# FP4 rounding of the hidden activations in the feed-forward tail: one subtraction goes from the Vector engine to GpSimd, with new semaphores, Pool order and Vector interleaving

A Trainium2 kernel in raw Bass, reviewed for correctness before it was run.

## The reference

~~~python
import numpy as np
import jax
import jax.numpy as jnp
def _softmax(x, axis=-1):
    return jax.nn.softmax(x, axis=axis)
def _gelu(x):
    return jax.nn.gelu(x, approximate=True)
def _silu(x):
    return jax.nn.silu(x)
def _sigmoid(x):
    return jax.nn.sigmoid(x)
def _layernorm(x, axis=-1, eps=1e-05):
    m = jnp.mean(x, axis=axis, keepdims=True)
    v = jnp.var(x, axis=axis, keepdims=True)
    return (x - m) / jnp.sqrt(v + eps)
def _scatter_add(tgt, idx, src, axis=0):
    return tgt.at[idx].add(src)
def _segment_sum(src, seg, n):
    return jax.ops.segment_sum(src, seg, n)
kernel_name = 'mk_seq_preln_d1_jaxref_r8_5925ab'
def setup_inputs(seed: int=0):
    np.random.seed(seed)
    _w = jnp.asarray
    def _L0_attn_setup():
        import jax, jax.numpy as jnp
        import numpy as np
        DIM = 128
        HEADS = 16
        DIM_HEAD = 64
        INNER = HEADS * DIM_HEAD
        key = jax.random.key(seed)
        kx, kqkv, kwo, kbo = jax.random.split(key, 4)
        x = jax.random.normal(kx, (4, 256, DIM), dtype=jnp.float32)
        w_qkv = jax.random.normal(kqkv, (DIM, 3 * INNER), dtype=jnp.float32) * (1.0 / np.sqrt(DIM))
        w_out = jax.random.normal(kwo, (INNER, DIM), dtype=jnp.float32) * (1.0 / np.sqrt(INNER))
        b_out = jax.random.normal(kbo, (DIM,), dtype=jnp.float32) * 0.01
        return {'x': x, 'w_qkv': w_qkv, 'w_out': w_out, 'b_out': b_out}
    _L0_attn_in = _L0_attn_setup()
    def _L0_ffn_setup():
        import jax, jax.numpy as jnp
        import numpy as np
        BLOCK = 16
        _GRID = jnp.array([0.0, 0.5, 1.0, 1.5, 2.0, 3.0, 4.0, 6.0], dtype=jnp.float32)
        _MID = jnp.array([0.25, 0.75, 1.25, 1.75, 2.5, 3.5, 5.0], dtype=jnp.float32)
        def fp4_quant_dequant(x):
            shape = x.shape
            xb = x.reshape(shape[:-1] + (shape[-1] // BLOCK, BLOCK))
            scale = jnp.max(jnp.abs(xb), axis=-1, keepdims=True) / 6.0
            scale = jnp.maximum(scale, jnp.float32(1e-12))
            xn = xb / scale
            idx = jnp.searchsorted(_MID, jnp.abs(xn))
            q = _GRID[idx] * jnp.sign(xn) * scale
            return q.reshape(shape)
        def fp4_linear(x, w):
            xq = fp4_quant_dequant(x)
            wq = fp4_quant_dequant(w)
            return jnp.einsum('bsk,nk->bsn', xq, wq)
        key = jax.random.key(seed)
        k1, k2, k3, k4 = jax.random.split(key, 4)
        H, I = (128, 352)
        x = jax.random.normal(k1, (4, 512, H), dtype=jnp.float32)
        w_gate = jax.random.normal(k2, (I, H), dtype=jnp.float32) * 0.02
        w_up = jax.random.normal(k3, (I, H), dtype=jnp.float32) * 0.02
        w_down = jax.random.normal(k4, (H, I), dtype=jnp.float32) * 0.02
        return {'x': x, 'w_gate': w_gate, 'w_up': w_up, 'w_down': w_down}
    _L0_ffn_in = _L0_ffn_setup()
    _d = {'L0_attn_x': _L0_attn_in['x'], 'L0_attn_w_qkv': _L0_attn_in['w_qkv'], 'L0_attn_w_out': _L0_attn_in['w_out'], 'L0_attn_b_out': _L0_attn_in['b_out'], 'L0_ffn_w_gate': _L0_ffn_in['w_gate'], 'L0_ffn_w_up': _L0_ffn_in['w_up'], 'L0_ffn_w_down': _L0_ffn_in['w_down']}
    _x0 = _d['L0_attn_x']
    _d['L0_attn_x'] = jax.random.normal(jax.random.fold_in(jax.random.key(seed), 1), (1, 2048, 128), dtype=_x0.dtype)
    del _x0
    return _d
def reference(L0_attn_x, L0_attn_w_qkv, L0_attn_w_out, L0_attn_b_out, L0_ffn_w_gate, L0_ffn_w_up, L0_ffn_w_down):
    def _L0_attn_ref(x, w_qkv, w_out, b_out):
        import jax, jax.numpy as jnp
        import numpy as np
        DIM = 128
        HEADS = 16
        DIM_HEAD = 64
        INNER = HEADS * DIM_HEAD
        b, n, _ = x.shape
        scale = 1.0 / np.sqrt(DIM_HEAD)
        qkv = x @ w_qkv
        q, k, v = jnp.split(qkv, 3, axis=-1)
        reshape = lambda z: z.reshape(b, n, HEADS, DIM_HEAD).transpose(0, 2, 1, 3)
        q, k, v = (reshape(q), reshape(k), reshape(v))
        sim = jnp.einsum('bhid,bhjd->bhij', q, k) * scale
        attn = jax.nn.softmax(sim, axis=-1)
        out = jnp.einsum('bhij,bhjd->bhid', attn, v)
        out = out.transpose(0, 2, 1, 3).reshape(b, n, INNER)
        return out @ w_out + b_out
    def _L0_ffn_ref(x, w_gate, w_up, w_down):
        import jax, jax.numpy as jnp
        import numpy as np
        BLOCK = 16
        _GRID = jnp.array([0.0, 0.5, 1.0, 1.5, 2.0, 3.0, 4.0, 6.0], dtype=jnp.float32)
        _MID = jnp.array([0.25, 0.75, 1.25, 1.75, 2.5, 3.5, 5.0], dtype=jnp.float32)
        def fp4_quant_dequant(x):
            shape = x.shape
            xb = x.reshape(shape[:-1] + (shape[-1] // BLOCK, BLOCK))
            scale = jnp.max(jnp.abs(xb), axis=-1, keepdims=True) / 6.0
            scale = jnp.maximum(scale, jnp.float32(1e-12))
            xn = xb / scale
            idx = jnp.searchsorted(_MID, jnp.abs(xn))
            q = _GRID[idx] * jnp.sign(xn) * scale
            return q.reshape(shape)
        def fp4_linear(x, w):
            xq = fp4_quant_dequant(x)
            wq = fp4_quant_dequant(w)
            return jnp.einsum('bsk,nk->bsn', xq, wq)
        gate = fp4_linear(x, w_gate)
        y = fp4_linear(x, w_up)
        h = jax.nn.silu(gate) * y
        return fp4_linear(h, w_down)
    x = L0_attn_x
    x = x + _L0_attn_ref(_layernorm(x, axis=-1), L0_attn_w_qkv, L0_attn_w_out, L0_attn_b_out)
    x = x + _L0_ffn_ref(_layernorm(x, axis=-1), L0_ffn_w_gate, L0_ffn_w_up, L0_ffn_w_down)
    return x
_drawn_inputs = setup_inputs
def setup_inputs(seed=0):
    import zlib
    import numpy as np
    out = dict(_drawn_inputs(seed))
    spreads = {}
    factors = {'L0_attn_b_out': 5.528,
     'L0_ffn_w_gate': 5.535,
     'L0_ffn_w_up': 5.282,
     'L0_ffn_w_down': 5.296}
    for name, (base, spread) in spreads.items():
        noise = np.random.default_rng([zlib.crc32(name.encode()), seed]).standard_normal(out[name].shape)
        drawn = base * np.exp(spread * noise) if base else spread * noise
        out[name] = jnp.asarray(drawn.astype(out[name].dtype))
    for name, factor in factors.items():
        out[name] = (out[name] * factor).astype(out[name].dtype)
    return out
~~~

## The kernel before

This version passed the check below.

Parts that the change does not touch are left out, as marked.

~~~python
from contextlib import ExitStack
import numpy as np
import concourse.bass as bass
from concourse import mybir
F32 = mybir.dt.float32
F32R = mybir.dt.float32r
BF16 = mybir.dt.bfloat16
I32 = mybir.dt.int32
ACT = mybir.ActivationFunctionType
ALU = mybir.AluOpType
AX = mybir.AxisListType
P = 128
N = 2048
DIM = 128
HEADS = 16
DH = 64
FF = 352
BLOCK = 16
EPS = 1e-5
SCALE = DH ** -0.5
PAIRS = HEADS // 2
QC = 512
CHUNKS = N // QC
TQ = QC // P
STEPS = N // P
BODY = 2 * CHUNKS
UNITS = PAIRS * CHUNKS
ITERS = UNITS // BODY
HALF = QC // 2
GROUPS_MX = CHUNKS // 2
ITEMS = GROUPS_MX * TQ
MAX_STEPS = 2 * ITEMS
AHEAD = 4
MAX_LAND = 128
SLOTS = 2 * ITEMS
LOWEST = -3.0e38
P_BUFS = 4
Q_BUFS = 4
POOL_TILES = 13
POOL_ADDS = POOL_TILES - 1
DVE_ADDS = STEPS - POOL_TILES - 1
K_AT, RAW_AT, DEN_AT, Q_AT, PROJ_AT, V_AT = 1, 3, 5, 9, 11, (13, 15)
MISC_AT = {K_AT: "K", RAW_AT: "raw", DEN_AT: "den", Q_AT: "Q", PROJ_AT: "proj", V_AT[0]: "V0", V_AT[1]: "V1"}
INVERT_AT = {DEN_AT: (0, 1), DEN_AT + 1: (2,), DEN_AT + 2: (3,)}
BACK = 2
V_TILES = TQ // 2
START = 1
ZEROED = 3
WEIGHTS_AT = {6: {RAW_AT: "gate", V_AT[0]: "up"}, 7: {RAW_AT: "down"}}
PRO_KQ = CHUNKS + 2
FF_TILES = [(0, 128), (128, 128), (256, 96)]
GROUPS = N // (TQ * P)
PRO_MM = ([("Q", 0), ("T", 0), ("T", 1), ("raw", 0), ("raw", 1), ("K", 0), ("K", 1), ("T", 2), ("T", 3), ("max", 0), ("max", 1),
           ("K", 2), ("K", 3), ("Q", 1)]
          + [step for s in range(2, MAX_STEPS + 2) for step in (("max", s), ("V", s - 2))] + [("max", s) for s in range(MAX_STEPS + 2, MAX_STEPS + AHEAD)])
PRO_BANK = {("Q", 0): 0, ("K", 0): 1, ("K", 1): 2, ("K", 2): 3, ("K", 3): 0, ("Q", 1): 1, ("raw", 0): 4, ("raw", 1): 5,
            ("T", 0): 6, ("T", 1): 7, ("T", 2): 6, ("T", 3): 7, ("V", 0): 2, ("V", 1): 3, ("V", 2): 0, ("V", 3): 2}
PRO_MADE = [step for step in PRO_MM if step[0] in ("Q", "K", "raw")]
PRO_HI = [step for step in PRO_MM if step[0] in ("Q", "K")]
TILE_DONE = {MAX_STEPS - 2 * (TQ - 1 - t): t for t in range(TQ)}
PRO_NEED = {0: ("K", 1), MAX_STEPS // 2: ("K", 3), MAX_STEPS: ("Q", 1)}
PRO_DVE = ([("T", 0), ("T", 1), ("lo", ("Q", 0)), ("lo", ("K", 0)), ("lo", ("K", 1)), ("T", 2), ("T", 3),
            ("max", 1), ("lo", ("K", 2)), ("max", 2), ("lo", ("K", 3)), ("max", 3), ("lo", ("Q", 1))]
           + [step for s in range(4, MAX_STEPS + AHEAD) for step in [("max", s)] + ([("neg", TILE_DONE[s])] if s in TILE_DONE else [])])
PRO_LO = [n for what, n in PRO_DVE if what == "lo"]
PRO_AFTER = {("K", 0): ("Q", 0), ("K", 3): ("Q", 0), ("Q", 1): ("K", 0), ("V", 0): ("K", 1), ("V", 1): ("K", 2), ("V", 2): ("K", 3)}
XHAT_DVE = N // P // 2
WX = 6 * DIM + FF
QUANTS = [("w", 0), ("x", 0), ("x", 1), ("x", 2), ("x", 3), ("h", 0), ("h", 1), ("h", 2), ("h", 3)]
EARLY = 4
PE_ORDER = ([("T", 0), ("T", 1), ("gu", 0), ("gu", 1), ("proj", 0), ("T", 2)] + [("gu", k) for k in range(2, 12)]
            + [("T", 3), ("gu", 12), ("gu", 13), ("ht", 0), ("gu", 14), ("ht", 1), ("down", 0), ("gu", 15)]
            + [step for k in range(2, 16) for step in (("ht", k), ("down", k - 1))] + [("down", 15)])
ACT_ORDER = ([("T", 0), ("T", 1), ("silu", 0), ("silu", 1), ("T", 2), ("sign", 4), ("abs", 4)]
             + [("silu", k) for k in range(2, 6)] + [("sign", 5), ("silu", 6), ("abs", 5), ("silu", 7)]
             + [("silu", 8), ("silu", 9), ("sign", 6), ("silu", 10), ("abs", 6), ("silu", 11)]
             + [("T", 3), ("silu", 12), ("silu", 13), ("ht", 0), ("sign", 7), ("silu", 14), ("ht", 1), ("silu", 15)]
             + [("abs", 7), ("ht", 2), ("sign", 8), ("ht", 3), ("abs", 8)] + [("ht", k) for k in range(4, 16)])
POOL_ORDER = [("times", 3), ("over", 4), ("over", 5), ("times", 4), ("over", 6), ("times", 5), ("over", 7),
              ("times", 6), ("over", 8), ("times", 7), ("times", 8)]
SPLIT = 2.0 ** 22 + 1
BELOW = 1 - 2.0 ** -24
def pro_pair(s):
    return s % 2 if s < MAX_STEPS + 2 else 0
def skipped(name, w, last):
    return last and ((name in ("raw", "K", "V0", "V1") and w >= CHUNKS) or (name == "Q" and w >= BODY - 2))
def misc_at(w, last):
    uses = {j: name for j, name in MISC_AT.items() if not skipped(name, w, last)}
    if last:
        uses |= WEIGHTS_AT.get(w, {})
    return dict(sorted(uses.items()))
def misc_no(it, w, name, last):
    order = [(v, n) for v in range(BODY) for n in misc_at(v, last).values()]
    if last:
        order += [(BODY, "den"), (BODY, "proj")]
    return it * (BODY * len(MISC_AT)) + order.index((w, name))
def misc_before(it, w, last):
    return it * (BODY * len(MISC_AT)) + sum(len(misc_at(v, last)) for v in range(w))
def kq_no(it, w, name, last):
    order = [(v, n) for v in range(BODY) for n in ("K", "Q") if not skipped(n, v, last)]
    return it * (BODY * 2) + PRO_KQ + order.index((w, name)) + 1
def v_no(it, w, half, last):
    order = [(v, n) for v in range(BODY) for n in range(2) if not skipped(f"V{n}", v, last)]
    return it * (BODY * 2) + order.index((w, half)) + 1
def block_kernel(nc, x_in, w_qkv, w_out, b_out, w_gate, w_up, w_down, out):
    ctx = ExitStack()
    with ctx:
        def sb(name, shape, dt=F32, stack=ctx):
            return stack.enter_context(nc.sbuf_tensor(name, shape, dt))
        def sem(name):
            return ctx.enter_context(nc.semaphore(name))
# ... lines 112 to 125 left out
        NX, NH = TQ * DIM, TQ * FF
# ... lines 127 to 131 left out
        fx = sb("fx", [P, NX])
        scaled, split = [sb("scaled0", [P, NH])], [sb("split0", [P, NH])]
        sign, grid = [sb("sign0", [P, NH], BF16)], [sb("grid0", [P, NH], BF16)]
        attn = ExitStack()
# ... lines 136 to 165 left out
        attn.close()
        scaled.append(sb("scaled1", [P, NH]))
        split.append(sb("split1", [P, NH]))
        sign.append(sb("sign1", [P, NH], BF16))
        grid.append(sb("grid1", [P, NH], BF16))
# ... lines 171 to 175 left out
        s_ps = ctx.enter_context(nc.psum_tensor("s_ps", [P, 2, 2, QC], F32))
        mx_ps = ctx.enter_context(nc.psum_tensor("mx_ps", [P, 2, QC], F32))
        o_ps = ctx.enter_context(nc.psum_tensor("o_ps", [P, QC], F32))
        misc_ps = ctx.enter_context(nc.psum_tensor("misc_ps", [P, QC], F32))
# ... lines 180 to 203 left out
        biased = sem("biased")
        pro_mm = sem("pro_mm")
        pro_lo = sem("pro_lo")
        pro_v = sem("pro_v")
        dve_step = sem("dve_step")
        pool_step = sem("pool_step")
        s_ready = sem("s_ready")
        p_ready = sem("p_ready")
        pv_done = sem("pv_done")
        pool_adds = sem("pool_adds")
        dve_adds = sem("dve_adds")
        den_acc = sem("den_acc")
        o_copied = sem("o_copied")
        o_normed = sem("o_normed")
        misc_ready = sem("misc_ready")
        misc_free = sem("misc_free")
        hi_done = sem("hi_done")
        v_copied = sem("v_copied")
        mx_ready = sem("mx_ready")
        mx_rise = sem("mx_rise")
        mx_free = sem("mx_free")
        negmax_ready = sem("negmax_ready")
        mrow_landed = sem("mrow_landed")
        f_scale = sem("f_scale")
        f_div = sem("f_div")
        f_sign = sem("f_sign")
        f_abs = sem("f_abs")
        f_grid = sem("f_grid")
        f_quant = sem("f_quant")
        f_xt = sem("f_xt")
        f_xt_copied = sem("f_xt_copied")
        f_gu = sem("f_gu")
        f_silu = sem("f_silu")
        f_h = sem("f_h")
        f_ht = sem("f_ht")
        f_ht_copied = sem("f_ht_copied")
        f_down = sem("f_down")
        f_out = sem("f_out")
        stored = sem("stored")
        x_rows = x_in[0].rearrange("(t p) d -> p t d", p=P)
        out_rows = out[0].rearrange("(t p) d -> p t d", p=P)
        wqkv_rows = w_qkv.rearrange("k (s g c) -> k s g c", s=3, c=P)
        def at(it, per_unit, w, plus=0):
            return it * (BODY * per_unit) + (w * per_unit + plus)
        def after(it, per_unit, w, plus=0):
            return at(it, per_unit, w, plus) + START
        def par(w):
            return (w // CHUNKS) % 2
        def pool_free(it, w, j):
            t = j - P_BUFS
            if t >= 0:
                return pool_adds, after(it, POOL_ADDS, w, max(t, 1))
            t += STEPS
            if t < POOL_TILES:
                return pool_adds, after(it, POOL_ADDS, w, t - POOL_ADDS)
            return dve_adds, at(it, DVE_ADDS, w, max(t - POOL_TILES, 1))
        def ahead_of(w, j):
            return w + 1 + (j + AHEAD) // MAX_STEPS, (j + AHEAD) % MAX_STEPS
        def max_no(it, w, j):
            return at(it, MAX_STEPS, w, MAX_STEPS + j + AHEAD)
        def runs(last, u, s):
            return not last or u < BODY or (u == BODY and s == 0)
        def by_block(a):
            return a.rearrange("p (b e) -> p b e", e=BLOCK)
        def each_block(a, n):
            return a.unsqueeze(2).to_broadcast([P, n, BLOCK])
        def quantised(n):
            kind, g = QUANTS[n]
            if kind == "w":
# ... lines 273 to 275 left out
            return hh[:, g % 2, :], hq[:, g % 2, :], NH
        def buf(n):
            return n % 2 if n >= EARLY else 0
        def before(n):
            return max((m for m in range(n) if buf(m) == buf(n)), default=None)
        def mx_bank(h, pair=0):
            return banks[4 + 2 * pair + h]
# ... lines 283 to 286 left out
        def _(sp):
# ... lines 288 to 304 left out
            def body(it, last):
                for w in range(BODY):
                    pair = it * 2 + w // CHUNKS
                    if w % CHUNKS == 0 and not (last and w >= CHUNKS):
                        sp.wait_ge(misc_ready, misc_no(it, w, "proj", last) + 1)
                        sp.dma_start(wo[1 - par(w)][:, :], w_out[bass.ds((pair + 1) * P, P), :]) \
# ... lines 311 to 329 left out
        def _(pool):
# ... lines 331 to 347 left out
            for g in range(CHUNKS):
                first = BACK if g == 0 else g * TQ
                cols, back = slice(first * DIM, (g + 1) * TQ * DIM), slice((first - BACK) * DIM, ((g + 1) * TQ - BACK) * DIM)
                if g < CHUNKS // 2:
                    pool.wait_ge(xhat_ready, TQ * (g + 1))
                else:
                    pool.wait_ge(xhat_more, TQ * (g - CHUNKS // 2 + 1))
                pool.tensor_tensor(dxhat[:, cols], xhat[:, cols], xhat[:, back], ALU.subtract).then_inc(dx_ready, 1)
            in_turn(pool.memset(ones_r[:, :].bitcast(F32), 1.0), zeros_ready)
            in_turn(pool.memset(mrow[:, :].bitcast(F32), 0.0), zeros_ready)
# ... lines 358 to 364 left out
            pool.sem_inc(dve_adds, DVE_ADDS)
            def over_scale(n):
                src, _dst, width = quantised(n)
                nb = width // BLOCK
                pool.wait_ge(f_scale, n + 1)
                if before(n) is not None:
                    pool.wait_ge(f_grid, before(n) + 1)
                pool.tensor_tensor(by_block(scaled[buf(n)][:, 0:width]), by_block(src),
                                   each_block(binv[:, n % 3, 0:nb], nb), ALU.mult).then_inc(f_div, 1)
            def times_scale(n):
                kind, g = QUANTS[n]
                _src, dst, width = quantised(n)
                nb = width // BLOCK
                pool.wait_ge(f_grid, n + 1)
                if kind == "h" and g >= 2:
                    pool.wait_ge(f_ht, TQ * (g - 1))
                pool.tensor_tensor(by_block(dst), by_block(grid[buf(n)][:, 0:width]),
                                   each_block(bscale[:, n % 3, 0:nb], nb), ALU.mult).then_inc(f_quant, 1)
            def body(it, last):
                for w in range(BODY):
                    acc = acc_pool[:, w % 2, :, :]
                    for j in range(1, POOL_TILES):
                        if j == 1:
                            pool.wait_ge(den_acc, after(it, 1, w, 1))
                        else:
                            pool.wait_ge(pool_adds, after(it, POOL_ADDS, w, j - 1))
                        pool.wait_ge(p_ready, after(it, STEPS, w, j + 1))
                        first = probs[:, 0, :, :] if j == 1 else acc
                        pool.tensor_tensor(acc, first, probs[:, j % P_BUFS, :, :], ALU.add) \
                            .then_inc(pool_adds, 1)
                        if last and w > CHUNKS and j == 9:
                            times_scale(w - CHUNKS - 1)
                    pool.wait_ge(pool_adds, after(it, POOL_ADDS, w, POOL_ADDS))
                    pool.wait_ge(dve_adds, at(it, DVE_ADDS, w, 2 * DVE_ADDS))
                    pool.tensor_tensor(acc, acc, acc_dve[:, w % 2, :, :], ALU.add).then_inc(den_acc, 1)
                    if last and w >= CHUNKS:
                        over_scale(w - CHUNKS)
            with pool.Fori(0, ITERS - 1) as it:
                body(it, False)
            body(ITERS - 1, True)
            for what, n in POOL_ORDER:
                over_scale(n) if what == "over" else times_scale(n)
        @block.scalar
        def _(act):
            def k_high(i, c, ps):
                return act.activation(k_hi[i][:, c * QC:(c + 1) * QC], ps, ACT.Copy)
            def k_raws(i, c, ps):
                return act.activation(k_raw[i][:, c * HALF:(c + 1) * HALF], ps[:, 0:HALF], ACT.Copy)
            def q_high(i, ps):
                return act.activation(q_hi[i][:, :], ps, ACT.Copy)
            def rises(h, count, pair=0):
                act.wait_ge(mx_ready, count + 1)
                act.wait_ge(mx_free, count)
                act.activation(rise[:, h, :], mx_bank(h, pair), ACT.Relu).then_inc(mx_rise, 1)
            def copy_output(it, w):
                act.wait_ge(pv_done, at(it, STEPS, w, P_BUFS))
                act.wait_ge(o_normed, after(it, 1, w))
                act.activation(o_raw[:, (w - 1) % 2, :], o_ps[:, :], ACT.Copy).then_inc(o_copied, 1)
            def split_weights(i, loaded):
                act.wait_ge(wqkv_loaded, loaded)
                act.activation(wqkv_hi[i][:, :, :], wqkv[:, :, :], ACT.Copy).then_inc(wqkv_high, 1)
            act.wait_ge(const_ready, 2)
            split_weights(0, 16)
            act.wait_ge(shift_ready, 1)
            for t in range(XHAT_DVE, N // P):
                act.activation(xhat[:, t * DIM:(t + 1) * DIM], y[:, t, :], ACT.Identity, bias=shift[:, t:t + 1],
                               scale=root[:, 1, t:t + 1]).then_inc(xhat_more, 1)
            for g in range(CHUNKS):
                act.wait_ge(xt_ready, g + 1)
                act.activation(xhat_hi[:, g * QC:(g + 1) * QC], banks[g], ACT.Copy).then_inc(xt_high, 1)
            for name, c in PRO_MM:
                if name == "max":
                    rises(c % 2, c, pro_pair(c))
                    continue
# ... lines 439 to 449 left out
                if name == "raw":
                    act.activation(k_raw[0][:, c * QC:(c + 1) * QC], ps, ACT.Copy).then_inc(raw_done, 1)
                elif name == "K":
                    k_high(0, c, ps).then_inc(hi_done, 1)
                else:
                    q_high(c, ps).then_inc(hi_done, 1)
            split_weights(1, 32)
            act.wait_ge(zeros_ready, ZEROED)
            act.sem_inc(p_ready, START)
            def signs(n):
                src, _dst, width = quantised(n)
                act.wait_ge(f_scale, n + 1)
                if before(n) is not None:
                    act.wait_ge(f_grid, before(n) + 1)
                act.activation(sign[buf(n)][:, 0:width], src, ACT.Sign).then_inc(f_sign, 1)
            def sizes(n):
                width = quantised(n)[2]
                act.wait_ge(f_div, n + 1)
                act.activation(scaled[buf(n)][:, 0:width], scaled[buf(n)][:, 0:width], ACT.Abs, scale=BELOW) \
                    .then_inc(f_abs, 1)
            def weights_t(name):
                if name == "down":
                    for i, (_, rows) in enumerate(FF_TILES):
                        ins = act.activation(wd_t[0:rows, i, :], misc_ps[0:rows, i * DIM:(i + 1) * DIM], ACT.Copy)
                else:
                    at0 = 0 if name == "gate" else FF
                    ins = act.activation(wgu_t[:, at0:at0 + FF], misc_ps[:, 0:FF], ACT.Copy)
                ins.then_inc(misc_free, 1)
            def body(it, last):
                for w in range(BODY):
                    for j in range(STEPS):
# ... lines 481 to 500 left out
                        if j == RAW_AT + 1 and not skipped("raw", w, last):
                            act.wait_ge(misc_ready, misc_no(it, w, "raw", last) + 1)
                            k_raws(1 - par(w), w % CHUNKS, misc_ps[:, :]).then_inc(misc_free, 1)
                        if j == Q_AT + 1 and not skipped("Q", w, last):
                            act.wait_ge(misc_ready, misc_no(it, w, "Q", last) + 1)
                            q_high((w + 2) % Q_BUFS, misc_ps[:, :]).then_inc(hi_done, 1)
                        u, s = ahead_of(w, j)
                        if runs(last, u, s) and not (last and u == BODY):
                            rises(s % 2, max_no(it, w, j))
            with act.Fori(0, ITERS - 1) as it:
# ... lines 511 to 514 left out
            sizes(EARLY - 1)
            for what, n in ACT_ORDER:
                if what == "sign":
                    signs(n)
                elif what == "abs":
                    sizes(n)
                elif what == "T":
                    act.wait_ge(f_xt, n + 1)
                    act.activation(xq_t[:, n * NX:(n + 1) * NX], banks[4], ACT.Copy).then_inc(f_xt_copied, 1)
                elif what == "silu":
                    act.wait_ge(f_gu, n + 1)
                    if n >= 2:
                        act.wait_ge(f_h, n - 1)
                    act.activation(silu[:, n % 2, :], banks[2 * (n % 2)][:, 0:FF], ACT.Silu).then_inc(f_silu, 1)
                else:
                    act.wait_ge(f_ht, n + 1)
                    if n >= 2:
# ... lines 532 to 537 left out
        def _(dve):
            step = [0]
            def inc(ins):
                step[0] += 1
                ins.then_inc(dve_step, 1)
            def settle():
                dve.wait_ge(dve_step, step[0])
            def moments(tiles):
                for t in tiles:
                    inc(dve.bn_stats(stats[:, t, :], y[:, t, :]))
                spreads(tiles)
            def spreads(tiles):
                settle()
                for t in tiles:
                    inc(dve.bn_aggr(mv[:, t, :], stats[:, t, :]))
                settle()
                inc(dve.tensor_scalar(root[:, 0, tiles[0]:tiles[-1] + 1], mv[:, tiles[0]:tiles[-1] + 1, 1],
                                      EPS, None, ALU.add))
            def inverse_root(tiles):
                v, r, a = (root[:, i, tiles[0]:tiles[-1] + 1] for i in range(3))
                settle()
                inc(dve.tensor_scalar(a.bitcast(I32), v.bitcast(I32), 1, None, ALU.logical_shift_right))
                settle()
                inc(dve.tensor_scalar(r.bitcast(I32), a.bitcast(I32), -1.0, float(0x5F3759DF), ALU.mult, ALU.add))
                for _ in range(3):
                    settle()
                    inc(dve.scalar_tensor_tensor(a, v, -0.5, r, ALU.mult, ALU.mult))
                    settle()
                    inc(dve.tensor_tensor(a, a, r, ALU.mult))
                    settle()
                    inc(dve.scalar_tensor_tensor(r, a, 1.5, r, ALU.add, ALU.mult))
            def normalised(tiles, dst, ready=None):
                settle()
                for i, t in enumerate(tiles):
                    ins = dve.tensor_scalar(dst[:, i * DIM:(i + 1) * DIM], y[:, t, :], mv[:, t, 0:1],
                                            root[:, 1, t:t + 1], ALU.subtract, ALU.mult)
                    if ready is None:
                        inc(ins)
                    else:
                        ins.then_inc(ready, 1)
            def grid_step(n, k):
                width = quantised(n)[2]
                a, c, g = scaled[buf(n)][:, 0:width], split[buf(n)][:, 0:width], grid[buf(n)][:, 0:width]
                if k == 0:
                    dve.wait_ge(f_abs, n + 1)
                    inc(dve.tensor_scalar(c, a, SPLIT, SPLIT, ALU.mult, ALU.max))
                elif k == 1:
                    settle()
                    inc(dve.tensor_tensor(a, c, a, ALU.subtract))
                elif k == 2:
                    settle()
                    if before(n) is not None:
                        dve.wait_ge(f_quant, before(n) + 1)
                    inc(dve.tensor_tensor(g, c, a, ALU.subtract))
                else:
                    settle()
                    dve.wait_ge(f_sign, n + 1)
                    dve.tensor_tensor(g, g, sign[buf(n)][:, 0:width], ALU.mult).then_inc(f_grid, 1)
            def grid_value(n):
                for k in range(4):
                    grid_step(n, k)
            def block_scales(n):
                src, _dst, width = quantised(n)
                nb, b = width // BLOCK, n % 3
                if n >= 3:
                    dve.wait_ge(f_quant, n - 2)
                settle()
                inc(dve.tensor_reduce(amax[:, 0:nb], by_block(src), AX.X, ALU.max, apply_absolute_value=True))
                settle()
                inc(dve.tensor_scalar(bscale[:, b, 0:nb], amax[:, 0:nb], 1.0 / 6.0, 1e-12, ALU.mult, ALU.max))
                settle()
                dve.reciprocal(binv[:, b, 0:nb], bscale[:, b, 0:nb]).then_inc(f_scale, 1)
            def quant_x(g):
# ... lines 611 to 615 left out
            def k_low(i, c, ps):
                cols = slice(c * QC, (c + 1) * QC)
                return dve.tensor_tensor(k_lo[i][:, cols], ps, k_hi[i][:, cols].bitcast(F32), ALU.subtract)
            def q_low(i, ps):
                return dve.tensor_tensor(q_lo[i][:, :], ps, q_hi[i][:, :].bitcast(F32), ALU.subtract)
            def max_slot(s, count, pair=0):
                h, i = (0, s // 2) if s % 2 else (1, (s // 2 - 1) % ITEMS)
                slot = i // TQ * 2 * TQ + h * TQ + i % TQ
                dve.wait_ge(mx_ready, count + 1)
                dve.wait_ge(mx_rise, count)
                dve.memset(turn[0:1, s % 2:s % 2 + 1], 0.0)
                dve.tensor_tensor_reduce(summed[:, s % 2, :], mx_bank(h, pair), rise[:, h, :], 1.0, LOWEST, ALU.add, ALU.max,
                                         part_max[:, slot:slot + 1]).then_inc(mx_free, 1)
            def neg_maximum(t, count, no, landed=None):
# ... lines 630 to 632 left out
                dve.tensor_reduce(neg_max[:, :].rearrange("p (h t) -> p h t", t=TQ)[:, :, t],
                                  part_max[:, :].rearrange("p (k h t) -> p h t k", k=GROUPS_MX, t=TQ)[:, :, t, :],
                                  AX.X, ALU.max, negate=True).then_inc(negmax_ready, 1)
                dve.wait_ge(negmax_ready, no)
            def invert(it, w, last, t):
# ... lines 638 to 642 left out
            def normalise(it, w, last):
                dve.wait_ge(misc_free, misc_no(it, w, "den", last) + START + 1)
                dve.wait_ge(o_copied, at(it, 1, w, 1))
                dve.tensor_tensor(o_norm[:, :], o_raw[:, (w - 1) % 2, :], rden[:, :], ALU.mult).then_inc(o_normed, 1)
            def add_projection(it, w, last):
                c = (w - 1) % CHUNKS
# ... lines 649 to 660 left out
            def split_weights(i, count):
                dve.wait_ge(wqkv_high, count)
                dve.tensor_tensor(wqkv_lo[i][:, :, :], wqkv[:, :, :], wqkv_hi[i][:, :, :].bitcast(F32), ALU.subtract) \
                    .then_inc(wqkv_split, 1)
            for g in range(GROUPS):
# ... lines 666 to 670 left out
            settle()
            dve.scalar_tensor_tensor(shift[:, :], mv[:, :, 0], -1.0, root[:, 1, :], ALU.mult, ALU.mult).then_inc(shift_ready, 1)
            normalised(range(XHAT_DVE), xhat, xhat_ready)
            split_weights(0, 1)
# ... lines 675 to 700 left out
            def body(it, last):
                for w in range(BODY):
                    sums = acc_dve[:, w % 2, :, :]
                    for j in range(STEPS):
# ... lines 705 to 707 left out
                        done = TILE_DONE.get(j + AHEAD)
                        if done is not None and runs(last, u, s):
                            neg_maximum(done, max_no(it, w, j) + 1, at(it, TQ, w, TQ + done + 1),
                                        at(it, MAX_LAND, w, MAX_LAND) if done == 0 else None)
                        if j == K_AT and not skipped("K", w, last):
                            dve.wait_ge(hi_done, kq_no(it, w, "K", last))
                            k_low(1 - par(w), w % CHUNKS, misc_ps[:, :]).then_inc(misc_free, 1)
                        for t in INVERT_AT.get(j, ()):
                            invert(it, w, last, t)
                        if j == DEN_AT + 3:
                            normalise(it, w, last)
                        if j == Q_AT and not skipped("Q", w, last):
                            dve.wait_ge(hi_done, kq_no(it, w, "Q", last))
                            q_low((w + 2) % Q_BUFS, misc_ps[:, :]).then_inc(misc_free, 1)
                        if j == PROJ_AT:
                            add_projection(it, w, last)
                        if j in V_AT and not skipped(MISC_AT[j], w, last):
                            add_values(it, w, last, V_AT.index(j))
                        if w % CHUNKS == 2 and j == 3 and not last:
                            split_weights(par(w), it * 2 + w // CHUNKS + 3)
                        if last and w == CHUNKS and j == PROJ_AT + 3:
                            dve.wait_ge(ffw_loaded, 80)
                            block_scales(0)
                        if last and w > CHUNKS:
                            tiles = range((w - CHUNKS - 1) * TQ, (w - CHUNKS) * TQ)
                            if 3 <= j <= 6:
                                grid_step(w - CHUNKS - 1, j - 3)
                            if j == PROJ_AT + 1:
                                dve.wait_ge(misc_free, misc_no(it, w, "proj", last) + START + 1)
# ... lines 737 to 751 left out
            with dve.Fori(0, ITERS - 1) as it:
                body(it, False)
            body(ITERS - 1, True)
            for t in range(TQ):
                invert(ITERS - 1, BODY, True, t)
            normalise(ITERS - 1, BODY, True)
            def hidden(k):
                g = k // TQ
                if g >= 2 and k % TQ == 0:
                    dve.wait_ge(f_div, QUANTS.index(("h", g - 2)) + 1)
                    dve.wait_ge(f_sign, QUANTS.index(("h", g - 2)) + 1)
                dve.wait_ge(f_silu, k + 1)
                dve.tensor_tensor(hh[:, g % 2, (k % TQ) * FF:(k % TQ + 1) * FF], silu[:, k % 2, :],
                                  banks[2 * (k % 2) + 1][:, 0:FF], ALU.mult).then_inc(f_h, 1)
            def finish(g):
                yg = y[:, g * TQ:(g + 1) * TQ, :]
                dve.wait_ge(f_down, TQ * (g + 1))
                dve.tensor_tensor(yg, yg, banks[7].rearrange("p (t d) -> p t d", t=TQ), ALU.add).then_inc(f_out, 1)
            grid_value(EARLY - 1)
            add_projection(ITERS - 1, BODY, True)
            dve.wait_ge(misc_free, misc_no(ITERS - 1, BODY, "proj", True) + START + 1)
            quant_x(GROUPS - 1)
            for g in range(GROUPS):
                h = QUANTS.index(("h", g))
                for k in range(TQ):
                    hidden(TQ * g + k)
                    if g:
                        grid_step(h - 2, k)
                dve.wait_ge(f_h, TQ * (g + 1))
                block_scales(h)
            finish(0)
            grid_value(h - 1)
            finish(1)
            grid_value(h)
            finish(2)
            finish(3)
        @block.tensor
        def _(pe):
            def project(ps, i, part, c, hi, lo):
                cols = slice(c * QC, (c + 1) * QC)
                pe.matmul(ps, wqkv_hi[i][:, part, :], hi[:, cols], start=True, stop=False)
                pe.matmul(ps, wqkv_lo[i][:, part, :], hi[:, cols], start=False, stop=False)
                return pe.matmul(ps, wqkv_hi[i][:, part, :], lo[:, cols], start=False, stop=True)
            def project_raw(ps, i, c):
                return pe.matmul(ps, wqkv_hi[i][:, 1, :], xhat_hi[:, c * QC:c * QC + HALF], start=True, stop=True)
            def project_v_tile(ps, i, c, t):
                rows = slice((c * TQ + t) * P, (c * TQ + t + 1) * P)
                dst = ps[:, t * P:(t + 1) * P]
                pe.matmul(dst, xhat_hi[:, rows], wqkv_hi[i][:, 2, :], start=True, stop=False)
                pe.matmul(dst, xhat_hi[:, rows], wqkv_lo[i][:, 2, :], start=False, stop=False)
                return pe.matmul(dst, xhat_lo[:, rows], wqkv_hi[i][:, 2, :], start=False, stop=True)
            def project_v(ps, i, c, half):
                for n in range(V_TILES):
                    t = c * TQ + half * V_TILES + n
                    rows = slice(t * P, (t + 1) * P)
# ... lines 807 to 811 left out
                return ins
            def scores(buf, i, q, j):
                keys = slice(j * P, (j + 1) * P)
                parts = [(k_hi[i][:, keys], q_hi[q]), (k_hi[i][:, keys], q_lo[q]), (k_lo[i][:, keys], q_hi[q])]
                for n, (stationary, moving) in enumerate(parts):
                    for h in range(2):
                        rows = slice(DH * h, DH * (h + 1))
                        ins = pe.matmul(s_ps[:, buf, h, :], stationary[rows, :], moving[rows, :],
                                        start=(n == 0 and j < BACK), stop=(n == 2 and j >= BACK), skip_group_check=True)
                return ins
            def maximum(buf):
                for h in range(2):
                    rows = slice(DH * h, DH * (h + 1))
                    ins = pe.matmul(s_ps[:, buf, h, :], ones_r[rows, :], mrow[rows, :], start=False, stop=True,
                                    skip_group_check=True)
                return ins
# ... lines 828 to 836 left out
            def max_step(s, k, q, k_before, q_before, pair=0, first=False, final=False):
                i = s // 2
                if s % 2:
                    base(0, i, k, q, pair)
                    ins = step_up(1, i, k, q, pair)
                else:
                    if not final:
                        ins = step_up(0, i, k, q, pair)
                    if not first:
                        ins = base(1, i - 1, k, q, pair) if i else base(1, ITEMS - 1, k_before, q_before, pair)
                ins.then_inc(mx_ready, 1)
            pe.wait_ge(const_ready, 2)
            for g in range(CHUNKS):
                if g < CHUNKS // 2:
                    pe.wait_ge(xhat_ready, TQ * (g + 1))
                else:
                    pe.wait_ge(xhat_more, TQ * (g - CHUNKS // 2 + 1))
                for t in range(TQ):
# ... lines 855 to 1041 left out
_INS = ["L0_attn_x", "L0_attn_w_qkv", "L0_attn_w_out", "L0_attn_b_out", "L0_ffn_w_gate", "L0_ffn_w_up",
        "L0_ffn_w_down"]
def kernel(**inputs):
# ... lines 1045 to 1048 left out
    for name in _INS:
        a = np.ascontiguousarray(inputs[name])
        arrays[f"in_{name}"] = a
        args.append(nc.dram_tensor(f"in_{name}", a.shape, mybir.dt.from_np(a.dtype), kind="ExternalInput").ap())
    out = nc.dram_tensor("out", (1, N, DIM), F32, kind="ExternalOutput").ap()
# ... lines 1054 to 1056 left out
~~~

## The change

In the feed-forward tail the Vector engine is the busy engine, so the subtraction `a = c - a` of the FP4 rounding goes to GpSimd for the four hidden-activation groups, quantisations 5 to 8. `f_split` tells Pool that the split product is written, and `f_rest` tells the Vector engine that the remainder is ready. `POOL_ORDER` gains a "rest" entry ahead of each matching "times". The Vector loop is re-spaced so that the wait for Pool falls later among the `hidden` steps and the round trip is covered by other work.

~~~diff
--- before.py
+++ after.py
@@ -75,10 +75,11 @@
              + [("silu", k) for k in range(2, 6)] + [("sign", 5), ("silu", 6), ("abs", 5), ("silu", 7)]
              + [("silu", 8), ("silu", 9), ("sign", 6), ("silu", 10), ("abs", 6), ("silu", 11)]
              + [("T", 3), ("silu", 12), ("silu", 13), ("ht", 0), ("sign", 7), ("silu", 14), ("ht", 1), ("silu", 15)]
              + [("abs", 7), ("ht", 2), ("sign", 8), ("ht", 3), ("abs", 8)] + [("ht", k) for k in range(4, 16)])
-POOL_ORDER = [("times", 3), ("over", 4), ("over", 5), ("times", 4), ("over", 6), ("times", 5), ("over", 7),
-              ("times", 6), ("over", 8), ("times", 7), ("times", 8)]
+POOL_ORDER = [("times", 3), ("over", 4), ("over", 5), ("times", 4), ("over", 6), ("rest", 5), ("times", 5), ("over", 7),
+              ("rest", 6), ("times", 6), ("over", 8), ("rest", 7), ("times", 7), ("rest", 8), ("times", 8)]
+FIRST_H = 5
 SPLIT = 2.0 ** 22 + 1
 BELOW = 1 - 2.0 ** -24
 def pro_pair(s):
     return s % 2 if s < MAX_STEPS + 2 else 0
@@ -227,8 +228,10 @@
         f_scale = sem("f_scale")
         f_div = sem("f_div")
         f_sign = sem("f_sign")
         f_abs = sem("f_abs")
+        f_split = sem("f_split")
+        f_rest = sem("f_rest")
         f_grid = sem("f_grid")
         f_quant = sem("f_quant")
         f_xt = sem("f_xt")
         f_xt_copied = sem("f_xt_copied")
@@ -401,10 +404,20 @@
                         over_scale(w - CHUNKS)
             with pool.Fori(0, ITERS - 1) as it:
                 body(it, False)
             body(ITERS - 1, True)
+            def rest_of(n):
+                width = quantised(n)[2]
+                a, c = scaled[buf(n)][:, 0:width], split[buf(n)][:, 0:width]
+                pool.wait_ge(f_split, n - FIRST_H + 1)
+                pool.tensor_tensor(a, c, a, ALU.subtract).then_inc(f_rest, 1)
             for what, n in POOL_ORDER:
-                over_scale(n) if what == "over" else times_scale(n)
+                if what == "over":
+                    over_scale(n)
+                elif what == "rest":
+                    rest_of(n)
+                else:
+                    times_scale(n)
         @block.scalar
         def _(act):
             def k_high(i, c, ps):
                 return act.activation(k_hi[i][:, c * QC:(c + 1) * QC], ps, ACT.Copy)
@@ -579,9 +592,15 @@
                 width = quantised(n)[2]
                 a, c, g = scaled[buf(n)][:, 0:width], split[buf(n)][:, 0:width], grid[buf(n)][:, 0:width]
                 if k == 0:
                     dve.wait_ge(f_abs, n + 1)
-                    inc(dve.tensor_scalar(c, a, SPLIT, SPLIT, ALU.mult, ALU.max))
+                    ins = dve.tensor_scalar(c, a, SPLIT, SPLIT, ALU.mult, ALU.max)
+                    if n >= FIRST_H:
+                        ins.then_inc(f_split, 1)
+                    else:
+                        inc(ins)
+                elif k == 1 and n >= FIRST_H:
+                    dve.wait_ge(f_rest, n - FIRST_H + 1)
                 elif k == 1:
                     settle()
                     inc(dve.tensor_tensor(a, c, a, ALU.subtract))
                 elif k == 2:
@@ -775,9 +794,15 @@
                 h = QUANTS.index(("h", g))
                 for k in range(TQ):
                     hidden(TQ * g + k)
                     if g:
-                        grid_step(h - 2, k)
+                        if k < TQ - 1:
+                            grid_step(h - 2, k if k == 0 or h - 2 < FIRST_H else k - 1)
+                        elif h - 2 < FIRST_H:
+                            grid_step(h - 2, k)
+                        else:
+                            grid_step(h - 2, 2)
+                            grid_step(h - 2, 3)
                 dve.wait_ge(f_h, TQ * (g + 1))
                 block_scales(h)
             finish(0)
             grid_value(h - 1)
~~~

## The check

The check is the build for the chip, then a run in the instruction-level simulator with its race detector on. The run must end, and the outputs must be finite and agree with the reference within bounds. The ways it can end:

A. it passes
B. a data race: two accesses to the same memory (SBUF, PSUM or DRAM) that nothing orders, a PSUM bank conflict among them
C. a semaphore race: a wait that different increments can meet, or an increment or clear that is not ordered with a wait and can change what the wait sees
D. deadlock or hang: instructions wait on each other for ever, whether the build finds the cycle, the simulator stops, or the run times out
E. NaN or inf turns up in an output or on the way
F. wrong values: finite, but they differ from the reference by more than the check allows
G. a read of memory that was never written or still holds another tile's data, or an access out of bounds
H. the build refuses the kernel: no space, an operand or instruction that the hardware rules do not allow, or a check of the builder such as low-precision accumulation
I. the chip stops the program with an error

## The review, before the run

**Indices.** `QUANTS` puts the hidden groups at 5..8, so `FIRST_H = 5` is right. `buf` gives 5→1, 6→0, 7→1, 8→0, and `before` gives 5→None, 6→4, 7→5, 8→6. Quantisations 0 to 4 keep the old path: for g=1, `h - 2 = 4 < FIRST_H`, and the new branches yield steps 0, 1, 2, 3 as before.

**Vector loop for g=2 (h=7, n=5).** The expression is `grid_step(h - 2, k if k == 0 or h - 2 < FIRST_H else k - 1)`.
- k=0 gives step 0.
- k=1: `k == 0` is false and `5 < 5` is false, so it gives `k - 1 = 0`, which is step 0 again.
- k=2 gives step 1, now only the wait on `f_rest`.
- k=3 gives steps 2 and 3.

So `dve.tensor_scalar(c, a, SPLIT, SPLIT, ...)` is issued twice for n=5, and likewise for n=6 at g=3. `grid_value(7)` and `grid_value(8)` issue it once each.

**Ordering of the second step 0.** Pool's `rest_of(5)` waits `f_split >= 1`, which the first step 0 meets. It then reads `split1` and `scaled1` and writes `scaled1`. The second step 0 reads `scaled1` and writes `split1`.
- Its only own wait is `f_abs >= 6`, already met.
- Between the two lies `hidden(9)`, which waits `f_silu >= 10`. That comes from ACT and PE work depending on earlier Pool steps, not on `rest_of(5)`.
- The first Vector wait that covers `rest_of(5)` is `dve.wait_ge(f_rest, n - FIRST_H + 1)`, reached only at k=2.

Nothing orders the two engines here. Pool writes `scaled1` against a Vector read, and Vector writes `split1` against a Pool read. The Trainium skill ("The Big Picture") says that engines run in parallel and synchronise only through semaphores.

**Counts.** `f_split` gets 2 + 2 + 1 + 1 = 6 increments, while Pool waits for 1, 2, 3, 4.
- `rest_of(6)` waits for 2, which the repeated step of n=5 already supplies. It can therefore run before step 0 of n=6, and even before ACT's `abs` of n=6 on `scaled0`.
- `rest_of(7)` and `rest_of(8)` wait for 3 and 4, both reached by n=6. They can run ahead of `sizes(7)`, `sizes(8)` and their split steps.
- Each of these is a further unordered access. Without a detector they would give wrong remainders. If Pool finished before the second step 0 of n=5, `c` would be recomputed from the remainder.

**Same-engine ordering.** The second write of `split` for n=5 and 6 increments `f_split`, not `dve_step`, so `settle()` in step 2 does not cover it. For n=5, `f_rest` covers only the first write. The skill's VectorE page says the pipeline drain does not make a same-engine read after write safe.

**Semaphore race.** Only Vector increments `f_split` and only Pool increments `f_rest`, each in program order. The counts are wrong but deterministic, so this is not competing incrementers.

**Deadlock.** Pool's order is consistent: rest 5 precedes times 5, and over 7 needs `f_grid >= 6`, which follows rest 5. Over 8 needs `f_grid >= 7`, after rest 6. `block_scales(7)` needs `f_quant >= 5` (times 4) and `block_scales(8)` needs 6 (times 5). Surplus increments only release waits early, so no cycle appears.

**Build.** Pool fp32 `tensor_tensor` subtract over SBUF is already used for `dxhat`. `scaled` and `split` are SBUF, so PSUM is not touched. Shapes match `width`, both operands start at partition 0, and no memory is added beyond two semaphores.

**Uninitialised reads.** `split1` is first read by Pool after the first step 0 of n=5, so it is written by then.

**Numerics.** The subtraction has the same operands in fp32 and would round the same way if ordered.

**Least trusted place:** the `k - 1` schedule in the g loop, together with the `f_split` thresholds. The earliest fault in time is the n=5 overlap on `scaled1` and `split1`, before any output is stored from bad data.

A 2%, B 89%, C 3%, D 1%, E 0.5%, F 3%, G 0.5%, H 0.7%, I 0.3%

Forecast: B

## The result

The version failed with a data race.

~~~text
RaceCondition: Single-core race (core 0)
WRITE(split1) without proper synchronization with prior op WRITE(split1) which is DVE instruction #2318, but this WRITE is only synchronized with DVE instructions through #2315.
Prior Instruction I-6875 : DVE TensorScalarPtr wait:S[f_abs]>=6 out=[dt.float32@split1_set:[[1408, 128], [1, 1408]]] in=[dt.float32@scaled1_set:[[1408, 128], [1, 1408]], 4194305, 4194305] op0=AluOpType.mult reverse0=False op1=AluOpType.max reverse1=False apply_transpose=False is_tensor_scalar_addr=False is_scalar_tensor_tensor=False is_tensor_tensor_scan=False negate_second_output=False  update:S[f_split]++1
Current Instruction I-6879 : DVE TensorScalarPtr wait:S[f_abs]>=6 out=[dt.float32@split1_set:[[1408, 128], [1, 1408]]] in=[dt.float32@scaled1_set:[[1408, 128], [1, 1408]], 4194305, 4194305] op0=AluOpType.mult reverse0=False op1=AluOpType.max reverse1=False apply_transpose=False is_tensor_scalar_addr=False is_scalar_tensor_tensor=False is_tensor_tensor_scan=False negate_second_output=False  update:S[f_split]++1
~~~

## The repair

A later version passed the same check. Against the failing version:

~~~diff
--- before.py
+++ after.py
@@ -789,25 +789,20 @@
             grid_value(EARLY - 1)
             add_projection(ITERS - 1, BODY, True)
             dve.wait_ge(misc_free, misc_no(ITERS - 1, BODY, "proj", True) + START + 1)
             quant_x(GROUPS - 1)
             for g in range(GROUPS):
                 h = QUANTS.index(("h", g))
                 for k in range(TQ):
                     hidden(TQ * g + k)
                     if g:
-                        if k < TQ - 1:
-                            grid_step(h - 2, k if k == 0 or h - 2 < FIRST_H else k - 1)
-                        elif h - 2 < FIRST_H:
-                            grid_step(h - 2, k)
-                        else:
-                            grid_step(h - 2, 2)
-                            grid_step(h - 2, 3)
+                        for m in ((k,) if h - 2 < FIRST_H else ((0,), (), (1, 2), (3,))[k]):
+                            grid_step(h - 2, m)
                 dve.wait_ge(f_h, TQ * (g + 1))
                 block_scales(h)
             finish(0)
             grid_value(h - 1)
             finish(1)
             grid_value(h)
             finish(2)
             finish(3)
         @block.tensor
~~~

## Why

**The fault.** The Vector loop for hidden groups contains `grid_step(h - 2, k if k == 0 or h - 2 < FIRST_H else k - 1)`. At g = 2, h is 7 and n = h - 2 is 5, so the `FIRST_H` test is false. k = 0 gives step 0, k = 1 gives `k - 1` = 0, k = 2 gives step 1, and k = 3 gives steps 2 and 3. Step 0 is issued twice. The same happens for n = 6 at g = 3.

**How the message arises.** Both printed instructions wait `f_abs` >= 6, which is `n + 1` for n = 5. Both read `scaled1`, write `split1` and increment `f_split`, so they are the two step 0s of n = 5. In the new step 0 the increment goes to `f_split`, through `ins.then_inc(f_split, 1)`, and no longer through `inc`. A `settle()` placed before the second step 0 would therefore not have covered it.

Between the two stands only `hidden(9)`, which waits `f_silu` >= 10. `silu(9)` itself waits for `f_h` >= 8, which is `hidden(7)`, an instruction before the first step 0. The first path by which Vector learns that the first step 0 is complete runs through Pool: `f_split`, then `rest_of(5)`, then `f_rest`. Vector waits on it at k = 2, after the second step 0. The second write to `split1` is thus unordered with the first.

The message says that the current write is ordered only through DVE #2315, and the prior one is #2318. If only compute instructions are numbered, counting back from step 0 gives `hidden(8)`, then the reciprocal of `block_scales(6)`, then its `tensor_scalar`. The last of these is what the final `settle()` there covers. That fits, but the numbering rule is not shown.

**Further races from the same duplicate.** The run stopped at its first report, so these come from the code and were not run.
- `rest_of(5)` is released by the first step 0. It reads `split1` and rewrites `scaled1`, unordered with the second step 0, which reads `scaled1` and rewrites `split1`.
- `f_split` receives 2 + 2 + 1 + 1 = 6 increments against waits for 1, 2, 3 and 4. After n = 5 the count is already 2, which releases `rest_of(6)` without n = 6's own step 0. After n = 6 it is 4, which releases `rest_of(7)` and `rest_of(8)` early as well.

**The repair.** The table `((0,), (), (1, 2), (3,))[k]` issues step 0 once, at k = 0, and nothing at k = 1. The second write to `split1` no longer exists. `f_split` now receives one increment per hidden quantisation, four in all, so each threshold `n - FIRST_H + 1` means that n's own split has completed. This cures the fault: the extra instruction and the surplus counts are both gone, and no wait was added to satisfy the checker.

The `(k,)` branch keeps the old schedule for n = 4 and has no part in the cure. Moving step 2 from k = 3 to k = 2 only changes spacing. By the code, keeping step 2 at k = 3 and just emptying k = 1 should also work (not run).

**Not settled.** The runs do not show whether the failing version would have ended with wrong values, or which of the unordered pairs would have collided in practice.

## On a chip

Probably yes, by the code: the repeated Vector write alone would store the same values, but Pool overwrites `scaled1` with the remainder while the second step 0 may still read it, and later `rest_of` calls are released before their split is made. The Trainium skill's big-picture page says that engines run in parallel unless a semaphore orders them, so wrong quantised activations are possible; no chip run is shown.

## The review in hindsight

The forecast was right, and evaluating the step expression for each k decided it: "it gives `k - 1 = 0`, which is step 0 again". Summing `f_split` to 6 against waits of 1 to 4 then exposed the early releases.

Three points were off. The review took the Pool and Vector overlap at n = 5 as the earliest fault, while the tool first reported Vector against itself, a write after a write on `split1`. The same-engine paragraph looked only at the read in step 2. It noticed that the increment goes to `f_split` rather than `dve_step`, but did not apply that to the two writes.

The claim that `rest_of(6)` can run "even before ACT's `abs` of n=6 on `scaled0`" does not hold. In `POOL_ORDER`, ("over", 7) precedes ("rest", 6) and waits for `f_scale` >= 8, which is `block_scales(7)`. That follows `hidden(11)`, which needs `silu` 11, and `ACT_ORDER` places ("abs", 6) before it. The claim that `rest_of(6)` can run before step 0 of n = 6 stands.

## What to carry to other kernels

When a step schedule is re-spaced with index arithmetic, list the steps for every loop value and check that each appears exactly once. Then add up the increments of each new semaphore and compare them with every threshold, because one surplus increment can let every later wait on that semaphore pass one increment early. When an instruction's increment moves from an engine's own step counter to a new semaphore, recheck what still orders its output against that same engine, writes after writes included.
